# Prefetch of second-phase inputs during the drain of the first phase, with a reordered second-phase SBUF layout and a copy-based gate split on VectorE

A Trainium2 kernel in raw Bass, reviewed for correctness before it was run.

## The reference

~~~python
import numpy as np
import jax
import jax.numpy as jnp
def _softmax(x, axis=-1):
    return jax.nn.softmax(x, axis=axis)
def _gelu(x):
    return jax.nn.gelu(x, approximate=True)
def _silu(x):
    return jax.nn.silu(x)
def _sigmoid(x):
    return jax.nn.sigmoid(x)
def _layernorm(x, axis=-1, eps=1e-5):
    m = jnp.mean(x, axis=axis, keepdims=True)
    v = jnp.var(x, axis=axis, keepdims=True)
    return (x - m) / jnp.sqrt(v + eps)
def _scatter_add(tgt, idx, src, axis=0):
    return tgt.at[idx].add(src)
def _segment_sum(src, seg, n):
    return jax.ops.segment_sum(src, seg, n)
kernel_name = 'mk_conv_preact_d1_conv_nchw256_7822c6'
def setup_inputs(seed: int = 0):
    np.random.seed(seed)
    _w = jnp.asarray
    def _rec_inputs():
        import jax
        import jax.numpy as jnp
        _gk = jax.random.key(seed)
        x = -8.268e-05 + 0.9999 * jax.random.normal(jax.random.fold_in(_gk, 1), (64, 256, 56, 56), jnp.float32)
        return x
    x = _rec_inputs()
    def _L0_conv_setup():
        import jax, jax.numpy as jnp
        import numpy as np
        from jax import lax
        T = 8
        EPS = 1e-05
        def _branch(x5, w, g, b, axis):
            y = jnp.moveaxis(x5, axis, 1)
            p = jnp.stack([y.max(axis=1), y.mean(axis=1)], axis=1)
            z = lax.conv_general_dilated(p, w, window_strides=(1, 1, 1), padding=[(1, 1), (1, 1), (1, 1)], dimension_numbers=('NCDHW', 'OIDHW', 'NCDHW'))
            mu = z.mean()
            var = ((z - mu) ** 2).mean()
            z = (z - mu) * lax.rsqrt(var + EPS) * g + b
            gate = jax.nn.sigmoid(z)
            return x5 * jnp.moveaxis(gate, 1, axis)
        key = jax.random.key(seed)
        ks = jax.random.split(key, 5)
        x = jax.random.normal(ks[0], (64, 256, 56, 56), jnp.float32)
        def w(k):
            return jax.random.normal(k, (1, 2, 3, 3, 3), jnp.float32) * 0.19
        return {'x': x, 'w_str': w(ks[1]), 'w_sr': w(ks[2]), 'w_trh': w(ks[3]), 'w_trw': w(ks[4]), 'gamma': jnp.ones((4,), jnp.float32), 'beta': jnp.zeros((4,), jnp.float32)}
    _L0_conv_all = _L0_conv_setup()
    _L0_conv_in = {k: v for k, v in _L0_conv_all.items() if k in ('w_str', 'w_sr', 'w_trh', 'w_trw', 'gamma', 'beta', )}
    del _L0_conv_all
    return {
        "x": x,
        "L0_conv_w_str": _L0_conv_in["w_str"],
        "L0_conv_w_sr": _L0_conv_in["w_sr"],
        "L0_conv_w_trh": _L0_conv_in["w_trh"],
        "L0_conv_w_trw": _L0_conv_in["w_trw"],
        "L0_conv_gamma": _L0_conv_in["gamma"],
        "L0_conv_beta": _L0_conv_in["beta"],
    }
def reference(x, L0_conv_w_str, L0_conv_w_sr, L0_conv_w_trh, L0_conv_w_trw, L0_conv_gamma, L0_conv_beta):
    import jax
    import jax.numpy as jnp
    def _L0_conv_ref(x, w_str, w_sr, w_trh, w_trw, gamma, beta):
        import jax, jax.numpy as jnp
        import numpy as np
        from jax import lax
        T = 8
        EPS = 1e-05
        def _branch(x5, w, g, b, axis):
            y = jnp.moveaxis(x5, axis, 1)
            p = jnp.stack([y.max(axis=1), y.mean(axis=1)], axis=1)
            z = lax.conv_general_dilated(p, w, window_strides=(1, 1, 1), padding=[(1, 1), (1, 1), (1, 1)], dimension_numbers=('NCDHW', 'OIDHW', 'NCDHW'))
            mu = z.mean()
            var = ((z - mu) ** 2).mean()
            z = (z - mu) * lax.rsqrt(var + EPS) * g + b
            gate = jax.nn.sigmoid(z)
            return x5 * jnp.moveaxis(gate, 1, axis)
        bn, c, h, w_ = x.shape
        B = bn // T
        x5 = x.reshape(B, T, c, h, w_)
        y1 = _branch(x5, w_str, gamma[0], beta[0], 2)
        y2 = _branch(x5, w_sr, gamma[1], beta[1], 1)
        y3 = _branch(x5, w_trh, gamma[2], beta[2], 3)
        y4 = _branch(x5, w_trw, gamma[3], beta[3], 4)
        out = 0.25 * (y1 + y2 + y3 + y4)
        return out.reshape(bn, c, h, w_)
    def _gn(v, G=32, eps=1e-5):
        B_, C_, H_, W_ = v.shape
        g = v.reshape(B_, G, C_ // G, H_, W_)
        m = jnp.mean(g, axis=(2, 3, 4), keepdims=True)
        s = jnp.var(g, axis=(2, 3, 4), keepdims=True)
        return ((g - m) / jnp.sqrt(s + eps)).reshape(v.shape)
    def _ln_c(v, eps=1e-6):
        m = jnp.mean(v, axis=1, keepdims=True)
        s = jnp.var(v, axis=1, keepdims=True)
        return (v - m) / jnp.sqrt(s + eps)
    def _ln_t(v, eps=1e-5):
        m = jnp.mean(v, axis=-1, keepdims=True)
        s = jnp.var(v, axis=-1, keepdims=True)
        return (v - m) / jnp.sqrt(s + eps)
    def _to_tokens(v):
        B_, C_, H_, W_ = v.shape
        return v.reshape(B_, C_, H_ * W_).transpose(0, 2, 1)
    def _from_tokens(t, like):
        B_, C_, H_, W_ = like.shape
        return t.transpose(0, 2, 1).reshape(B_, C_, H_, W_)
    x = x + _L0_conv_ref(_gn(x), L0_conv_w_str, L0_conv_w_sr, L0_conv_w_trh, L0_conv_w_trw, L0_conv_gamma, L0_conv_beta)
    return x
_drawn_inputs = setup_inputs
def setup_inputs(seed=0):
    import zlib
    import numpy as np
    out = dict(_drawn_inputs(seed))
    spreads = {'L0_conv_gamma': (1.0, 0.6), 'L0_conv_beta': (0.0, 2.0)}
    factors = {'L0_conv_w_str': 45.564}
    for name, (base, spread) in spreads.items():
        noise = np.random.default_rng([zlib.crc32(name.encode()), seed]).standard_normal(out[name].shape)
        drawn = base * np.exp(spread * noise) if base else spread * noise
        out[name] = jnp.asarray(drawn.astype(out[name].dtype))
    for name, factor in factors.items():
        out[name] = (out[name] * factor).astype(out[name].dtype)
    return out
~~~

## The kernel before

This version passed the check below.

Parts that the change does not touch are left out, as marked.

~~~python
from contextlib import ExitStack
import numpy as np
import concourse.bass as bass
from concourse import mybir
F32 = mybir.dt.float32
BF16 = mybir.dt.bfloat16
ALU = mybir.AluOpType
ACT = mybir.ActivationFunctionType
AX = mybir.AxisListType
P = 128
T = 8
HALVES = 2
STEPS = HALVES * T
GROUP = 8
H = W = 56
HW = H * W
EPS_ = 1e-5
SLOTS = 4
ROWS = 4
AROWS = 24
FIRST, SECOND = -3, 3
CT = 29
NCT = -(-P * HALVES // CT)
CIN = CT + 2
KIN = CIN * 4
MOUT = CT * 4
MLAST = 4 * (P * HALVES - CT * (NCT - 1))
CPAD = CT * NCT + 2
# ... lines 29 to 32 left out
ODD = PL2 + W
# ... lines 34 to 38 left out
RING = {"2": RING2, "34": RING34, "1": RING1}
RB, CQ = 28, 4
NHB, NO = H // RB, W // CQ
BLK = RB * CQ
NBLK = NHB * NO
PER = NO // 2
NGRP = NBLK // PER
CH = 8 * W
CHUNKS = HW // CH
COLS = 32
G2 = -(-CHUNKS // 3)
TEAR = H * 2
def dims(base, offset, *pairs):
    return bass.AP(tensor=base.tensor, offset=base.offset + offset, ap=[list(base.ap[0])] + [list(p) for p in pairs])
def units_of_entry():
# ... lines 54 to 64 left out
def build(nc, x, w_str, w_sr, w_trh, w_trw, gamma, beta, k_sq, k_mask, k_mask1, k_kind, k_gate, k_sel, out):
    B = x.shape[0] // T
    xt = x.rearrange("(b t) (g c) h w -> b g t c (h w)", t=T, c=P)
    ot = out.rearrange("(b t) (g c) h w -> b g t c (h w)", t=T, c=P)
    ZC = B * T * HW // P
    units, unit_step = units_of_entry()
    NU = len(units)
    counted = [q for q in range(NU) if units[q][0] != "t"]
    ctx = ExitStack()
    with ctx:
        def sem(name):
            return ctx.enter_context(nc.semaphore(name))
        p2_d = nc.dram_tensor("p2_d", [B, CPAD, ROW2], F32)
        p34_d = nc.dram_tensor("p34_d", [B, CPAD, ROW34], F32)
        p1_d = nc.dram_tensor("p1_d", [B, NHB, T + 2, HW // NHB], F32)
        s1_d = nc.dram_tensor("s1_d", [B, T + 2, HW], F32)
        z2_d = nc.dram_tensor("z2_d", [B, CT * NCT, HW], F32)
        z34_d = nc.dram_tensor("z34_d", [B, CT * NCT, T * 2 * W], F32)
        z1_d = nc.dram_tensor("z1_d", [B, T, H, W], F32)
        g1_d = nc.dram_tensor("g1_d", [3, B * T * HW], BF16)
        st_d = nc.dram_tensor("st_d", [B, HALVES, P, 2 * T], F32)
        words = 212800 // 4
        S = ctx.enter_context(nc.sbuf_tensor("S", [P, words], F32))
        def taker(at, end):
            place = [at]
            def take(*shape, dt=F32):
                n = int(np.prod(shape))
                n = n if dt == F32 else n // 2
# ... lines 93 to 104 left out
        V = take(SLOTS, HW)
        IDN = take(P)
        GRP = take(3, P)
        ONES = take(P)
        EPS = take(1)
        CONST = take(2)
        GB = take(8)
        KG = take(24)
# ... lines 113 to 115 left out
        FIN = take(4, 4)
        FT = take(4, 4)
        FM = take(4, 2)
        FD = take(4, 2)
        FV = take(4)
        SCL = take(2, 4)
        common_end = used[0]
        ACC = take(HALVES, 2, 2 * PL2)
        HT = take(HW // 2)
        JUNK = take(HW, dt=BF16)
# ... lines 126 to 130 left out
        CM = take(HALVES, T * NBLK)
        CB = take(T * NBLK)
        CS = take(CH)
        PICK = take(2 * COLS - 1)
# ... lines 135 to 138 left out
        BAND = take(3, 9, MOUT)
        BAND1 = take(9, H)
        RM = take(HALVES, 2, T)
        SUM = take(2)
        CEN = take(2)
        SQ = take(2)
        ER = take(2)
        SG = take(2)
        NMR = take(2)
        MD = take(2, 2)
        take3, _ = taker(IN2B.offset, IN2B.offset + RING2 * IN2)
        MASK = take3(3, CT)
        MASK1 = take3(3, H)
        KIND = take3(8)
        WB = take3(4, 54)
        WK = take3(27)
        R9 = take3(3, 9, 3)
        RP = take3(3, 8, 3)
        TMP = take3(9 * H)
        take2, _ = taker(common_end, words)
        AB = take2(2, HW)
        G2Z = take2(HW)
        G2F = take2(HW)
        G2P = take2(2, 3, HW, dt=BF16)
        SELR = take2(ROWS, HW, dt=BF16)
        G34Z = take2(T * 2 * W)
        G34F = take2(T * 2 * W)
        G34P = take2(2, 3, T * 2 * W, dt=BF16)
        GT = take2(2, 3, P, dt=BF16)
        IDB = take2(P, dt=BF16)
        RM2 = take2(2, 2, T)
        R4 = take2(2, T)
        take4, _ = taker(AB.offset, AB.offset + 2 * HW)
        Z1F = take4(ZC)
        Z1P = take4(3, ZC, dt=BF16)
        PS = ctx.enter_context(nc.psum_tensor("PS", [P, 8, 512], F32))
        SUMS, STAT, CONV = 4, 5, 6
        consts_in = sem("consts_in")
        x_in = [sem(f"x_in{i}") for i in range(SLOTS)]
        zeros_up = sem("zeros_up")
        pads_out = sem("pads_out")
        pool_init = sem("pool_init")
# ... lines 181 to 194 left out
        transposed = sem("transposed")
        c_summed = sem("c_summed")
        cs_up = sem("cs_up")
        maxed = sem("maxed")
        w_summed = sem("w_summed")
        t_summed = sem("t_summed")
        h_tree = sem("h_tree")
# ... lines 202 to 242 left out
        CONSTS = 16 * 12
        PADS = 16 * (2 * (1 + B) + 4)
# ... lines 245 to 248 left out
        def lagged(i, lag, first, last):
            return not (first and i < lag) and not (last and i >= lag)
        def run(eng, step):
            for i in range(STEPS):
                step(0, i, True, False)
            with eng.Fori(1, B) as b:
                for i in range(STEPS):
                    step(b, i, False, False)
            for i in range(STEPS):
                step(B, i, False, True)
        def placed(b, i):
            found = [(b - 1 - unit_step[q] // STEPS, q, *units[q]) for q in range(NU) if unit_step[q] % STEPS == i]
            return [u for u in found if not isinstance(u[0], int) or 0 <= u[0] < B]
        def place(b, i, k):
            return placed(b, i)[k:k + 1]
        def late(b, i):
            return place(b, i - 1, 1) if i else place(b - 1, STEPS - 1, 1)
        def q_of(kind, u):
            return units.index((kind, u))
        def frame_slot(t):
            return t % 2, (t + 1) // 2
        def pooled(g, kind, t, branch):
            p, q = frame_slot(t)
            return P34[:, g, (kind * 2 + p) * 2 + branch, q * W:(q + 1) * W]
        def plane(g, kind):
            return dims(ACC, (g * 2 + kind) * 2 * PL2, (ODD, 2), (W, H // 2), (1, W))
        def tile_rows(slot):
            return V[:, slot, :].rearrange("p (q e w) -> p e q w", e=2, w=W)
        def blocks(slot, k):
            return dims(V[:, slot, :], k // NO * RB * W + k % NO, (NO, BLK))
        def over_c(g, t, k):
            return dims(CM, (g * T + t // 4 * 4) * NBLK + (k // NO * 4 + t % 4) * NO + k % NO, (1, PER))
        def split_gates(eng, ops, e, g):
            eng.wait_ge(g2_up, e + 1)
            eng.wait_ge(g34_up, e + 1)
            k = 9 * e
            for full, rest, parts in ((G2F, G2Z, G2P[:, g]), (G34F, G34Z, G34P[:, g])):
                zero = dims(CONST, 0, (0, full.shape[-1]))
                ops.tensor_tensor(parts[:, 0, :], full, zero, ALU.add).then_inc(split, 1)
                eng.wait_ge(split, k + 1)
                ops.tensor_tensor(rest, full, parts[:, 0, :], ALU.subtract).then_inc(split, 1)
                eng.wait_ge(split, k + 2)
                ops.tensor_tensor(parts[:, 1, :], rest, zero, ALU.add).then_inc(split, 1)
                eng.wait_ge(split, k + 3)
                ops.tensor_tensor(parts[:, 2, :], rest, parts[:, 1, :], ALU.subtract).then_inc(split, 1)
                k = k + 4
            eng.wait_ge(rm_in, (e + 1) * 16)
            ops.tensor_tensor(R4[:, g, :], RM2[:, g, 1, :], dims(CONST, 1, (0, T)), ALU.mult).then_inc(split, 1)
        block = ctx.enter_context(nc.Block())
        @block.sync
        def _(sp):
            small = [(IDN, k_sq[:, 0, :]), (GRP, k_sq[:, 1:4, :]), (MASK[0:KIN], k_mask),
                     (MASK1[0:2 * H], k_mask1), (KIND, k_kind),
                     (KG, k_gate),
                     (GB[:, 0:4], gamma.rearrange("(o n) -> o n", o=1).broadcast_to([P, 4])),
# ... lines 304 to 306 left out
            def pads():
                zero = ACC[:, 1].rearrange("p k n -> p (k n)")
                sp.wait_ge(zeros_up, 1)
                for d, n in ((p2_d, ROW2), (p34_d, ROW34)):
                    sp.dma_start(d[:, 0, :], zero[0:B, 0:n]).then_inc(pads_out, 16)
                    for b in range(B):
                        sp.dma_start(d[b, P * HALVES + 1:CPAD, :],
                                     zero[0:CPAD - P * HALVES - 1, 0:n]).then_inc(pads_out, 16)
                for tt in (0, T + 1):
                    sp.dma_start(p1_d[:, :, tt, :].rearrange("b h n -> (b h) n"),
                                 zero[0:NHB * B, 0:HW // NHB]).then_inc(pads_out, 16)
                    sp.dma_start(s1_d[:, tt, :], zero[0:B, 0:HW]).then_inc(pads_out, 16)
            def unit_in(e, kind, u):
                if kind == "t":
                    return
                ring = RING[kind]
                if u >= ring:
# ... lines 324 to 339 left out
            def unit_store(e, q, kind, u):
                sp.wait_ge(unit_out, e * NU + q + 1)
                if kind == "2":
                    ct, kc = u // 2, u % 2
                    rows = z2_d[e, CT * ct:CT * (ct + 1), :].rearrange("c (j n) -> (c j) n", j=4)
                    sp.dma_start(rows[:, kc * N2:(kc + 1) * N2], Z2B[0:MOUT, u % RING2, :]).then_inc(z2_out[u % RING2], 16)
                elif kind == "34":
# ... lines 347 to 351 left out
                else:
                    m = T // 2 * NO
                    for th in range(2):
                        for hb in range(NHB):
                            rows = p1_d[e, hb, 1 + T // 2 * th:1 + T // 2 * (th + 1), :].rearrange(
                                "t (o n) -> (t o) n", o=NO)
                            src = P1T[hb * m:(hb + 1) * m, th * BLK:(th + 1) * BLK]
                            sp.dma_start(rows, src).then_inc(p1_out, 16)
            def units_in(b, i):
                for e, q, kind, u in placed(b, i) if i < STEPS else placed(b + 1, 0):
                    unit_in(e, kind, u)
            def step1(b, i, first, last):
                if i + 1 == FIRST % STEPS and not last:
                    if not first:
                        sp.wait_ge(unit_mm, b * NU - sum(k >= i for k in unit_step))
                    sp.wait_ge(p2_out[0], (b + 1) * 16)
                    sp.wait_ge(p34_out[0], (b + 1) * 16)
                    sp.wait_ge(pads_out, PADS)
                    assert all(units[q][0] == "1" for q in range(NU) if unit_step[q] >= i)
                if i + 1 == unit_step[q_of("1", 0)] and not first:
                    sp.wait_ge(p1_out, b * 64)
                    sp.wait_ge(s1_out, b * 16 * CHUNKS)
                for k in () if last else (0, 1) if i == 0 else (i + 1,) if i + 1 < STEPS else ():
                    slot, n = k % SLOTS, at(b, k)
                    if not (first and k < SLOTS):
                        sp.wait_ge(h_tree, 7 * (n - SLOTS + 1))
                        sp.wait_ge(maxed, n - SLOTS + 1)
                        sp.wait_ge(w_summed, n - SLOTS + 1)
                        sp.wait_ge(t_summed, n - SLOTS + 1)
                        sp.wait_ge(c_summed, n - SLOTS + 1)
                    sp.dma_start(V[:, slot, :], xt[b, k // T, k % T]).then_inc(x_in[slot], 16)
                if first and i == 0:
                    for dst, src in small:
                        sp.dma_start(dst, src).then_inc(consts_in, 16)
                if first and i == 2:
                    pads()
                if i + 1 != SECOND:
                    units_in(b, i + 1)
                g = {T + 2: 0, 2: 1}.get(i)
                if (g == 0 and not last) or (g == 1 and not first):
                    e = b if g == 0 else b - 1
                    n = at(e, T * (g + 1))
                    sp.wait_ge(h_tree, 7 * n)
                    sp.wait_ge(maxed, n)
                    sp.wait_ge(t_summed, n)
                    sp.wait_ge(w_summed, n)
                    sp.wait_ge(rm_up, n)
                    sp.dma_start(p2_d[e, 1 + P * g:1 + P * (g + 1), :],
                                 ACC[:, g].rearrange("p k n -> p (k n)")).then_inc(p2_out[g], 16)
                    sp.dma_start(p34_d[e, 1 + P * g:1 + P * (g + 1), :],
                                 P34[:, g].rearrange("p k n -> p (k n)")).then_inc(p34_out[g], 16)
                    sp.dma_start(st_d[e, g], RM[:, g].rearrange("p a n -> p (a n)")).then_inc(st_out[g], 16)
                for e, q, kind, u in placed(b, i - 1) if i else placed(b - 1, STEPS - 1):
                    unit_store(e, q, kind, u)
                if i + 1 == SECOND and not first:
                    e = b - 1
                    sp.wait_ge(cs_up, e + 1)
# ... lines 409 to 413 left out
                    sp.wait_ge(p34_out[1], (e + 1) * 16)
                    units_in(b, SECOND)
            run(sp, step1)
            for s in z2_out:
                sp.wait_ge(s, 16 * B * UNITS2 // RING2)
            for s in z34_out:
                sp.wait_ge(s, 16 * B * NCT // RING34)
            for s in z1_out:
                sp.wait_ge(s, 16 * B)
            for g in range(HALVES):
                sp.wait_ge(st_out[g], 16 * B)
            sp.wait_ge(unit_stat, B * len(counted))
            sp.wait_ge(unit_mm, B * NU)
            sp.wait_ge(c_maxed, B * STEPS * NGRP)
            sp.wait_ge(p1_out, B * 64)
            sp.wait_ge(s1_out, B * 16 * CHUNKS)
            sp.dma_start(G2F[0:TEAR, :], k_sel).then_inc(sel_in, 16)
            sp.dma_start(Z1F, z1_d.rearrange("b t h w -> (b t h w)").rearrange("(p n) -> p n", p=P)).then_inc(z1_in, 16)
            g1_rows = g1_d.rearrange("s (n c) -> n s c", c=HW)
            def step2(b, i, first, last):
                n, g, t = at(b, i), i // T, i % T
                if not last and t == 0:
                    if later(b) or g:
                        sp.wait_ge(split, 9 * (b * HALVES + g))
                    sp.dma_start(G2Z, z2_d[b, P * g:P * (g + 1), :]).then_inc(z2_in, 16)
                    sp.dma_start(G34Z, z34_d[b, P * g:P * (g + 1), :]).then_inc(z34_in, 16)
                if not last and t == 2:
                    if not first:
                        sp.wait_ge(done, n - 10)
                    sp.dma_start(RM2[:, g].rearrange("p a n -> p (a n)"), st_d[b, g]).then_inc(rm_in, 16)
                if lagged(i, 10, first, last):
                    j = (i - 10) % STEPS
                    e = b if i >= 10 else b - 1
                    sp.wait_ge(done, n - 9)
                    sp.dma_start(ot[e, j // T, j % T], V[:, j % SLOTS, :]).then_inc(y_out[j % SLOTS], 16)
                if first and i == 7:
                    sp.wait_ge(g1_split, 1)
                    for s in range(3):
                        sp.dma_start(g1_d[s].rearrange("(p n) -> p n", p=P), Z1P[:, s, :]).then_inc(g1_out, 16)
                if lagged(i, 7, first, last):
                    j = (i - 7) % STEPS
                    e = b if i >= 7 else b - 1
                    if first and i == 7:
                        sp.wait_ge(g1_out, 48)
                        sp.wait_ge(sel_up, 1)
                    if not (first and i < 7 + ROWS):
                        sp.wait_ge(gates_mm, (n - 7 - ROWS + 1) * G2)
                    sp.dma_start(SELR[TEAR:TEAR + 3, j % ROWS, :], g1_rows[e * T + j % T]).then_inc(row_in[j % ROWS], 16)
                    if not (first and i < 11):
                        sp.wait_ge(y_out[j % SLOTS], (e * (STEPS // SLOTS) + j // SLOTS) * 16)
                    sp.dma_start(V[:, j % SLOTS, :], xt[e, j // T, j % T]).then_inc(y_in[j % SLOTS], 16)
            run(sp, step2)
            for s in y_out:
                sp.wait_ge(s, 16 * B * STEPS // SLOTS)
        @block.gpsimd
        def _(eng):
            nc.gpsimd.memset(ACC.rearrange("p a b n -> p (a b n)"), 0.0).then_inc(zeros_up, 1)
            nc.gpsimd.memset(CONST[:, 0:1], 0.0).then_inc(pool_init, 1)
            nc.gpsimd.memset(CONST[:, 1:2], 0.25).then_inc(pool_init, 1)
            eng.wait_ge(pool_init, 2)
            def step1(b, i, first, last):
                if not lagged(i, 2, first, last):
                    return
                j, n = (i - 2) % STEPS, at(b, i - 2)
                g, t = j // T, j % T
                v = V[:, j % SLOTS, :]
                k = 7 * n
                eng.wait_ge(v_up, n + 1)
                if not (first and i == 2):
                    eng.wait_ge(h_tree, k)
                nc.gpsimd.tensor_tensor(HT, v[:, 0:HW // 2], v[:, HW // 2:HW], ALU.add).then_inc(h_tree, 1)
                if t == 0:
                    if not first:
                        eng.wait_ge(p2_out[g], b * 16)
                        eng.wait_ge(p34_out[g], b * 16)
                    elif g:
                        eng.wait_ge(pads_out, PADS)
                    else:
                        eng.wait_ge(zeros_up, 1)
                    nc.gpsimd.tensor_tensor(plane(g, 1), tile_rows(j % SLOTS),
                                            dims(CONST, 0, (0, 2), (0, H // 2), (0, W)), ALU.add).then_inc(t_summed, 1)
                else:
                    eng.wait_ge(t_summed, n)
                    nc.gpsimd.tensor_tensor(plane(g, 1), plane(g, 1), tile_rows(j % SLOTS),
                                            ALU.add).then_inc(t_summed, 1)
                for rows in (14, 7, 3):
                    k = k + 1
                    eng.wait_ge(h_tree, k)
                    nc.gpsimd.tensor_tensor(HT[:, 0:rows * W], HT[:, 0:rows * W], HT[:, rows * W:2 * rows * W],
                                            ALU.add).then_inc(h_tree, 1)
                k = k + 1
                eng.wait_ge(h_tree, k)
                nc.gpsimd.tensor_tensor(HT[:, 0:W], HT[:, 0:W], HT[:, 6 * W:7 * W], ALU.add).then_inc(h_tree, 1)
                nc.gpsimd.tensor_tensor(HT[:, W:2 * W], HT[:, W:2 * W], HT[:, 2 * W:3 * W], ALU.add).then_inc(h_tree, 1)
                eng.wait_ge(h_tree, k + 2)
                nc.gpsimd.tensor_tensor(pooled(g, 1, t, 0), HT[:, 0:W], HT[:, W:2 * W], ALU.add).then_inc(h_tree, 1)
            run(eng, step1)
            def step2(b, i, first, last):
                g, t = i // T, i % T
                if last or t != 4 or (first and not g):
                    return
                e, n = b * HALVES + g, at(b, i)
                if not first:
                    eng.wait_ge(gates_mm, (n - 12) * G2)
                    eng.wait_ge(a_up, (n - 12) * G2)
                split_gates(eng, nc.gpsimd, e, g)
            run(eng, step2)
        @block.scalar
        def _(act):
            def unit(e, q, kind, u):
                act.wait_ge(unit_mm, e * NU + q + 1)
                src = PS[:, CONV + q % 2, :]
                if kind == "t":
                    for s in z1_out:
                        act.wait_ge(s, e * 16)
                    act.wait_ge(unit_stat, e * len(counted))
                    nc.scalar.copy(P1T[0:BLK, 0:2 * BLK], src[0:BLK, 0:2 * BLK]).then_inc(unit_out, 1)
                    return
                ring = RING[kind]
                outs = {"2": z2_out, "34": z34_out, "1": z1_out}[kind]
# ... lines 534 to 536 left out
                act.wait_ge(unit_stat, e * len(counted) + before)
                dst, m, width = {"2": (Z2B, MOUT, N2), "34": (Z34B, MOUT, 2 * N34), "1": (Z1B, H, T // 2 * W)}[kind]
                dst, src = dst[0:m, u % ring, :], src[0:m, 0:width]
                if kind == "1":
                    dst = dst.rearrange("p (t q o) -> p t o q", q=CQ, o=NO)
                    src = src.rearrange("p (t o q) -> p t o q", q=CQ, o=NO)
                nc.scalar.copy(dst, src).then_inc(unit_out, 1)
            act.wait_ge(dve_init, 1)
            def step1(b, i, first, last):
                n = at(b, i)
                if i == 2 and not first:
                    act.wait_ge(c_summed, at(b, 0))
                    if later(b - 1):
                        act.wait_ge(s1_out, (b - 1) * 16 * CHUNKS)
# ... lines 551 to 558 left out
                if not last:
                    slot, par = i % SLOTS, i % 2
                    act.wait_ge(x_in[slot], (b * (STEPS // SLOTS) + i // SLOTS + 1) * 16)
                    if not (first and i == 0):
                        act.wait_ge(squared, n)
                    nc.scalar.activation(JUNK, V[:, slot, :], ACT.Copy,
                                         accum_out=SUM[:, par:par + 1]).then_inc(summed, 1)
                    act.wait_ge(summed, n + 1)
                    nc.scalar.mul(CEN[:, par:par + 1], SUM[:, par:par + 1], -1.0 / (HW * W)).then_inc(centred, 1)
                for e, q, kind, u in late(b, i):
                    unit(e, q, kind, u)
# ... lines 570 to 573 left out
                if lagged(i, 2, first, last):
# ... lines 575 to 577 left out
                    if not (first and i == 2):
                        act.wait_ge(w_summed, m)
                    if t == 0 and not first:
                        act.wait_ge(p34_out[g], b * 16)
                    sums = pooled(g, 1, t, 1)
                    for h in range(AROWS):
                        ins = nc.scalar.activation(JUNK2[:, h, :], V[:, j % SLOTS, h * W:(h + 1) * W], ACT.Copy,
                                                   accum_out=sums[:, h:h + 1])
                    ins.then_inc(w_summed, 1)
                for e, q, kind, u in place(b, i, 0):
                    unit(e, q, kind, u)
# ... lines 589 to 599 left out
            gate(Z1F, Z1F, 0).then_inc(g1_up, 1)
            act.wait_ge(sel_up, 1)
            def step2(b, i, first, last):
                g, t = i // T, i % T
# ... lines 604 to 616 left out
                if not last and t == 2:
                    if later(b) or g:
                        act.wait_ge(split, 9 * e)
                    act.wait_ge(z2_in, (e + 1) * 16)
                    gate(G2F.rearrange("p (k j w) -> p j k w", j=4, w=W),
                         G2Z.rearrange("p (j k w) -> p j k w", j=4, w=W), 1).then_inc(g2_up, 1)
                    act.wait_ge(z34_in, (e + 1) * 16)
                    for s in range(2):
# ... lines 625 to 629 left out
        def _(dve):
# ... lines 631 to 646 left out
            def bands(branch):
# ... lines 648 to 657 left out
                for qo in range(3):
                    band = dims(BAND, (branch * 9 + qo * 3) * MOUT, (MOUT, 3), (4, CT), (1, 4))[0:KIN]
                    tmp = dims(TMP, 0, (MOUT, 3), (4, CT), (1, 4))[0:KIN]
                    for dc in range(3):
                        link(nc.vector.tensor_tensor(tmp if dc else band,
                                                     dims(MASK, dc * CT, (0, 3), (1, CT), (0, 4))[0:KIN],
                                                     dims(RP, dc * 24 + (4 - 2 * qo) * 3, (1, 3), (0, CT), (3, 4))[0:KIN],
                                                     ALU.mult))
                        if dc:
                            link(nc.vector.tensor_tensor(band, band, tmp, ALU.add))
            def bands1():
                weights(0, 5, 6)
                band = BAND1[0:2 * H].rearrange("p a b -> p (a b)")
                for dh in range(3):
                    link(nc.vector.tensor_tensor(
                        (TMP[0:2 * H] if dh else band).rearrange("p (a b c) -> p a b c", a=3, b=3),
                        dims(MASK1, dh * H, (0, 3), (0, 3), (1, H))[0:2 * H],
                        dims(WK, dh * 3, (9, 3), (1, 3), (0, H))[0:2 * H], ALU.mult))
                    if dh:
                        link(nc.vector.tensor_tensor(band, band, TMP[0:2 * H], ALU.add))
                nc.vector.memset(TMP[:, 0:1], 0.0).then_inc(bands_up, 1)
            def stat(e, q, kind, u):
                if kind == "t":
                    return
                dve.wait_ge(unit_out, e * NU + q + 1)
                if kind == "2":
                    ins = nc.vector.bn_stats(S2[0:MOUT, e, u, :], Z2B[0:MOUT, u % RING2, :])
                elif kind == "34":
                    for s in range(2):
                        ins = nc.vector.bn_stats(S34[0:MOUT, s, e, u, :], Z34B[0:MOUT, u % RING34, s * N34:(s + 1) * N34])
                else:
                    ins = nc.vector.bn_stats(S1[0:H, e, u, :], Z1B[0:H, u, :])
                ins.then_inc(unit_stat, 1)
            def step1(b, i, first, last):
                n = at(b, i)
                if first and 1 <= i <= 4:
                    bands(i - 1) if i < 4 else bands1()
                tile_here = lagged(i, 2, first, last)
                if tile_here:
                    j, m = (i - 2) % STEPS, at(b, i - 2)
                    g, t, slot = j // T, j % T, j % SLOTS
                    v = V[:, slot, :]
                    if t == 0 and not first:
                        dve.wait_ge(p34_out[g], b * 16)
                        dve.wait_ge(p2_out[g], b * 16)
                def over_channels(gr):
                    dve.wait_ge(transposed, m * NGRP + gr + 1)
                    nc.vector.tensor_reduce(over_c(g, t, gr * PER)[0:BLK],
                                            dims(PS[:, :, :], gr % 2 * 1024, (P, PER), (1, P))[0:BLK],
                                            AX.X, ALU.max).then_inc(c_maxed, 1)
                if i == 2 and not first:
# ... lines 709 to 717 left out
                if not last:
# ... lines 719 to 726 left out
                    nc.vector.scalar_tensor_tensor(out=ER[:, p0:p0 + 1], in0=MD[:, p0, 0:1], scalar=MD[:, p0, 0:1],
                                                   in1=SQ[:, p0:p0 + 1], op0=ALU.mult, op1=ALU.add).then_inc(e_up, 1)
                if tile_here:
                    if t == 0:
# ... lines 731 to 733 left out
                    else:
                        dve.wait_ge(maxed, m)
                        nc.vector.tensor_tensor(plane(g, 0), plane(g, 0), tile_rows(slot), ALU.max)
                    over_channels(2)
# ... lines 738 to 745 left out
                if tile_here:
                    nc.vector.tensor_reduce(pooled(g, 1, t, 1)[:, AROWS:H],
                                            v[:, AROWS * W:HW].rearrange("p (h w) -> p h w", w=W), AX.X, ALU.add).then_inc(maxed, 1)
                    over_channels(3)
            run(dve, step1)
            dve.wait_ge(unit_stat, B * len(counted))
            full = 6 * (UNITS2 - 2)
            link(nc.vector.bn_aggr(FIN[0:H, 0, 0:2], S1[0:H].rearrange("p a b c -> p (a b c)")))
            link(nc.vector.bn_aggr(FIN[0:MOUT, 1, 0:2], dims(S2, 0, (6 * UNITS2, B), (1, full))[0:MOUT]))
            link(nc.vector.bn_aggr(FIN[0:MLAST, 1, 2:4], dims(S2, full, (6 * UNITS2, B), (1, 12))[0:MLAST]))
            for s in range(2):
                at_s = s * B * NCT * 6
                link(nc.vector.bn_aggr(FIN[0:MOUT, 2 + s, 0:2], dims(S34, at_s, (6 * NCT, B), (1, 6 * NCT - 6))[0:MOUT]))
                link(nc.vector.bn_aggr(FIN[0:MLAST, 2 + s, 2:4],
                                       dims(S34, at_s + 6 * NCT - 6, (6 * NCT, B), (1, 6))[0:MLAST]))
            nc.vector.memset(TMP[:, 0:1], 0.0).then_inc(fin_up, 1)
            dve.wait_ge(fin_mm, 1)
            weight = KG[:, 0:16].rearrange("p (a b) -> p a b", a=4)
            link(nc.vector.tensor_tensor(FT, PS[:, STAT, 0:16].rearrange("p (a b) -> p a b", a=4), weight, ALU.mult))
            link(nc.vector.tensor_tensor(FM, FT[:, :, 0:2], FT[:, :, 2:4], ALU.add))
            link(nc.vector.tensor_tensor(FD, dims(FIN, 0, (4, 4), (2, 2)), dims(FM, 0, (2, 4), (0, 2)), ALU.subtract))
            link(nc.vector.tensor_tensor(FD, FD, FD, ALU.mult))
            nc.vector.tensor_tensor(FD, FD, KG[:, 16:24].rearrange("p (a b) -> p a b", a=4), ALU.mult).then_inc(fin_up, 1)
            dve.wait_ge(fin_mm, 2)
            link(nc.vector.tensor_tensor(FT[:, :, 0:2], PS[:, STAT, 16:24].rearrange("p (a b) -> p a b", a=4),
                                         dims(KG, 0, (4, 4), (2, 2)), ALU.mult))
            link(nc.vector.tensor_tensor(FV, FT[:, :, 0], FT[:, :, 1], ALU.add))
            nc.vector.tensor_tensor(FV, FV, FM[:, :, 1], ALU.add).then_inc(fin_up, 1)
            dve.wait_ge(fin_sg, 1)
            link(nc.vector.reciprocal(FT[:, 1, :], FT[:, 0, :]))
            link(nc.vector.tensor_tensor(SCL[:, 0, :], GB[:, 0:4], FT[:, 1, :], ALU.mult))
            link(nc.vector.tensor_tensor(FT[:, 2, :], FM[:, :, 0], SCL[:, 0, :], ALU.mult))
            nc.vector.tensor_tensor(SCL[:, 1, :], GB[:, 4:8], FT[:, 2, :], ALU.subtract).then_inc(scl_up, 1)
            dve.wait_ge(sel_in, 16)
            for a in range(ROWS):
                link(nc.vector.tensor_copy(SELR[0:TEAR, a, :], G2F[0:TEAR, :]))
            link(nc.vector.memset(GT[96:P, :, 0, :], 1.0))
            nc.vector.tensor_copy(IDB, IDN).then_inc(sel_up, 1)
            dve.wait_ge(g1_up, 1)
            link(nc.vector.tensor_copy(Z1P[:, 0, :], Z1F))
            link(nc.vector.tensor_tensor(Z1F, Z1F, Z1P[:, 0, :], ALU.subtract))
            link(nc.vector.tensor_copy(Z1P[:, 1, :], Z1F))
            nc.vector.tensor_tensor(Z1P[:, 2, :], Z1F, Z1P[:, 1, :], ALU.subtract).then_inc(g1_split, 1)
            dve.wait_ge(pool_init, 2)
            split_gates(dve, nc.vector, 0, 0)
            def step2(b, i, first, last):
                if lagged(i, 8, first, last):
                    j, m = (i - 8) % STEPS, at(b, i - 8)
                    dve.wait_ge(gt_mm, m + 1)
                    if not (first and i < 10):
                        dve.wait_ge(gates_mm, (m - 1) * G2)
                    nc.vector.tensor_copy(GT[0:TEAR, j % 2].rearrange("p a b -> p (a b)"),
                                          PS[0:TEAR, 7, 0:3 * P // 2].bitcast(BF16)).then_inc(gt_up, 1)
                if lagged(i, 9, first, last):
                    j, m = (i - 9) % STEPS, at(b, i - 9)
                    e = b if i >= 9 else b - 1
                    g, t, slot = j // T, j % T, j % SLOTS
                    v, mean = V[:, slot, :], RM2[:, g, 0, t:t + 1]
                    dve.wait_ge(y_in[slot], (e * (STEPS // SLOTS) + j // SLOTS + 1) * 16)
                    dve.wait_ge(rm_in, (e * HALVES + g + 1) * 16)
                    dve.wait_ge(a_up, (m + 1) * G2)
                    nc.vector.scalar_tensor_tensor(out=v, in0=v, scalar=mean, in1=AB[:, j % 2, :], op0=ALU.add,
                                                   op1=ALU.mult).then_inc(scaled, 1)
                    dve.wait_ge(scaled, m + 1)
# ... lines 810 to 812 left out
        def _(pe):
# ... lines 814 to 857 left out
            def step1(b, i, first, last):
# ... lines 859 to 862 left out
                def turn(gr):
# ... lines 864 to 882 left out
                    if gr == NGRP - 1:
                        ins.then_inc(c_summed, 1)
                def some(k):
                    for e, q, kind, u in place(b, i, k):
# ... lines 887 to 912 left out
            nc.tensor.matmul(PS[:, STAT, 16:24], ONES, FD.rearrange("p a b -> p (a b)"), start=True,
                             stop=True).then_inc(fin_mm, 1)
            pe.wait_ge(sel_up, 1)
            def step2(b, i, first, last):
                if lagged(i, 8, first, last):
                    j, m = (i - 8) % STEPS, at(b, i - 8)
                    e = b if i >= 8 else b - 1
                    g, t = j // T, j % T
                    pe.wait_ge(split, 9 * (e * HALVES + g + 1))
                    if not (first and i == 8):
                        pe.wait_ge(gt_up, m)
# ... lines 924 to 928 left out
                if lagged(i, 9, first, last):
# ... lines 930 to 932 left out
                    pe.wait_ge(gt_up, m + 1)
                    pe.wait_ge(row_in[j % ROWS], (e * (STEPS // ROWS) + j // ROWS + 1) * 16)
                    for gr in range(G2):
                        if not (first and i == 9 and gr < 2):
# ... lines 937 to 986 left out
def kernel(x, L0_conv_w_str, L0_conv_w_sr, L0_conv_w_trh, L0_conv_w_trw, L0_conv_gamma, L0_conv_beta):
# ... lines 988 to 994 left out
    for name, a in arrays:
        a = np.ascontiguousarray(a)
        feed[name] = a
        args.append(nc.dram_tensor(name, a.shape, mybir.dt.from_np(a.dtype), kind="ExternalInput").ap())
    out = nc.dram_tensor("out", x.shape, F32, kind="ExternalOutput").ap()
# ... lines 1000 to 1003 left out
~~~

## The change

The second phase used to start cold: its selector matrix, first four x tiles and first z2 block were fetched only after the first phase had fully drained. The change issues those loads in the last trip of the first phase, once the accumulator planes and the V slots are free, and builds SELR, GT and IDB there as well. To allow it, G2Z, G2F, GT, IDB and SELR are laid over ACC, which is idle by then, and an assert guards the fit. The first gate split on VectorE also uses `tensor_copy` in place of an add of zero.

~~~diff
--- before.py
+++ after.py
@@ -154,19 +154,20 @@
         WK = take3(27)
         R9 = take3(3, 9, 3)
         RP = take3(3, 8, 3)
         TMP = take3(9 * H)
-        take2, _ = taker(common_end, words)
-        AB = take2(2, HW)
+        take2, used2 = taker(common_end, words)
         G2Z = take2(HW)
         G2F = take2(HW)
+        GT = take2(2, 3, P, dt=BF16)
+        IDB = take2(P, dt=BF16)
+        SELR = take2(ROWS, HW, dt=BF16)
+        assert used2[0] <= ACC.offset + 4 * 2 * PL2
+        AB = take2(2, HW)
         G2P = take2(2, 3, HW, dt=BF16)
-        SELR = take2(ROWS, HW, dt=BF16)
         G34Z = take2(T * 2 * W)
         G34F = take2(T * 2 * W)
         G34P = take2(2, 3, T * 2 * W, dt=BF16)
-        GT = take2(2, 3, P, dt=BF16)
-        IDB = take2(P, dt=BF16)
         RM2 = take2(2, 2, T)
         R4 = take2(2, T)
         take4, _ = taker(AB.offset, AB.offset + 2 * HW)
         Z1F = take4(ZC)
@@ -277,19 +278,18 @@
         def blocks(slot, k):
             return dims(V[:, slot, :], k // NO * RB * W + k % NO, (NO, BLK))
         def over_c(g, t, k):
             return dims(CM, (g * T + t // 4 * 4) * NBLK + (k // NO * 4 + t % 4) * NO + k % NO, (1, PER))
-        def split_gates(eng, ops, e, g):
+        def split_gates(eng, copy, ops, e, g):
             eng.wait_ge(g2_up, e + 1)
             eng.wait_ge(g34_up, e + 1)
             k = 9 * e
             for full, rest, parts in ((G2F, G2Z, G2P[:, g]), (G34F, G34Z, G34P[:, g])):
-                zero = dims(CONST, 0, (0, full.shape[-1]))
-                ops.tensor_tensor(parts[:, 0, :], full, zero, ALU.add).then_inc(split, 1)
+                copy(parts[:, 0, :], full).then_inc(split, 1)
                 eng.wait_ge(split, k + 1)
                 ops.tensor_tensor(rest, full, parts[:, 0, :], ALU.subtract).then_inc(split, 1)
                 eng.wait_ge(split, k + 2)
-                ops.tensor_tensor(parts[:, 1, :], rest, zero, ALU.add).then_inc(split, 1)
+                copy(parts[:, 1, :], rest).then_inc(split, 1)
                 eng.wait_ge(split, k + 3)
                 ops.tensor_tensor(parts[:, 2, :], rest, parts[:, 1, :], ALU.subtract).then_inc(split, 1)
                 k = k + 4
             eng.wait_ge(rm_in, (e + 1) * 16)
@@ -367,8 +367,20 @@
                     sp.wait_ge(p2_out[0], (b + 1) * 16)
                     sp.wait_ge(p34_out[0], (b + 1) * 16)
                     sp.wait_ge(pads_out, PADS)
                     assert all(units[q][0] == "1" for q in range(NU) if unit_step[q] >= i)
+                if last and i == SECOND + 1:
+                    sp.wait_ge(h_tree, 7 * B * STEPS)
+                    sp.wait_ge(maxed, B * STEPS)
+                    sp.wait_ge(w_summed, B * STEPS)
+                    sp.wait_ge(t_summed, B * STEPS)
+                    sp.wait_ge(c_summed, B * STEPS)
+                    sp.dma_start(G2F[0:TEAR, :], k_sel).then_inc(sel_in, 16)
+                if last and SECOND + 2 <= i < SECOND + 2 + SLOTS:
+                    k = i - SECOND - 2
+                    sp.dma_start(V[:, k, :], xt[0, 0, k]).then_inc(y_in[k], 16)
+                if last and i == SECOND + 2 + SLOTS:
+                    sp.dma_start(G2Z, z2_d[0, 0:P, :]).then_inc(z2_in, 16)
                 if i + 1 == unit_step[q_of("1", 0)] and not first:
                     sp.wait_ge(p1_out, b * 64)
                     sp.wait_ge(s1_out, b * 16 * CHUNKS)
                 for k in () if last else (0, 1) if i == 0 else (i + 1,) if i + 1 < STEPS else ():
@@ -426,17 +438,16 @@
             sp.wait_ge(unit_mm, B * NU)
             sp.wait_ge(c_maxed, B * STEPS * NGRP)
             sp.wait_ge(p1_out, B * 64)
             sp.wait_ge(s1_out, B * 16 * CHUNKS)
-            sp.dma_start(G2F[0:TEAR, :], k_sel).then_inc(sel_in, 16)
             sp.dma_start(Z1F, z1_d.rearrange("b t h w -> (b t h w)").rearrange("(p n) -> p n", p=P)).then_inc(z1_in, 16)
             g1_rows = g1_d.rearrange("s (n c) -> n s c", c=HW)
             def step2(b, i, first, last):
                 n, g, t = at(b, i), i // T, i % T
                 if not last and t == 0:
                     if later(b) or g:
                         sp.wait_ge(split, 9 * (b * HALVES + g))
-                    sp.dma_start(G2Z, z2_d[b, P * g:P * (g + 1), :]).then_inc(z2_in, 16)
+                        sp.dma_start(G2Z, z2_d[b, P * g:P * (g + 1), :]).then_inc(z2_in, 16)
                     sp.dma_start(G34Z, z34_d[b, P * g:P * (g + 1), :]).then_inc(z34_in, 16)
                 if not last and t == 2:
                     if not first:
                         sp.wait_ge(done, n - 10)
@@ -458,11 +469,11 @@
                         sp.wait_ge(sel_up, 1)
                     if not (first and i < 7 + ROWS):
                         sp.wait_ge(gates_mm, (n - 7 - ROWS + 1) * G2)
                     sp.dma_start(SELR[TEAR:TEAR + 3, j % ROWS, :], g1_rows[e * T + j % T]).then_inc(row_in[j % ROWS], 16)
-                    if not (first and i < 11):
+                    if not (first and i < 7 + SLOTS):
                         sp.wait_ge(y_out[j % SLOTS], (e * (STEPS // SLOTS) + j // SLOTS) * 16)
-                    sp.dma_start(V[:, j % SLOTS, :], xt[e, j // T, j % T]).then_inc(y_in[j % SLOTS], 16)
+                        sp.dma_start(V[:, j % SLOTS, :], xt[e, j // T, j % T]).then_inc(y_in[j % SLOTS], 16)
             run(sp, step2)
             for s in y_out:
                 sp.wait_ge(s, 16 * B * STEPS // SLOTS)
         @block.gpsimd
@@ -508,16 +519,18 @@
                 eng.wait_ge(h_tree, k + 2)
                 nc.gpsimd.tensor_tensor(pooled(g, 1, t, 0), HT[:, 0:W], HT[:, W:2 * W], ALU.add).then_inc(h_tree, 1)
             run(eng, step1)
             def step2(b, i, first, last):
+                def add_zero(dst, src):
+                    return nc.gpsimd.tensor_tensor(dst, src, dims(CONST, 0, (0, src.shape[-1])), ALU.add)
                 g, t = i // T, i % T
                 if last or t != 4 or (first and not g):
                     return
                 e, n = b * HALVES + g, at(b, i)
                 if not first:
                     eng.wait_ge(gates_mm, (n - 12) * G2)
                     eng.wait_ge(a_up, (n - 12) * G2)
-                split_gates(eng, nc.gpsimd, e, g)
+                split_gates(eng, add_zero, nc.gpsimd, e, g)
             run(eng, step2)
         @block.scalar
         def _(act):
             def unit(e, q, kind, u):
@@ -691,8 +704,14 @@
             def step1(b, i, first, last):
                 n = at(b, i)
                 if first and 1 <= i <= 4:
                     bands(i - 1) if i < 4 else bands1()
+                if last and i == SECOND + 2:
+                    dve.wait_ge(sel_in, 16)
+                    for a in range(ROWS):
+                        link(nc.vector.tensor_copy(SELR[0:TEAR, a, :], G2F[0:TEAR, :]))
+                    link(nc.vector.memset(GT[96:P, :, 0, :], 1.0))
+                    nc.vector.tensor_copy(IDB, IDN).then_inc(sel_up, 1)
                 tile_here = lagged(i, 2, first, last)
                 if tile_here:
                     j, m = (i - 2) % STEPS, at(b, i - 2)
                     g, t, slot = j // T, j % T, j % SLOTS
@@ -775,20 +794,15 @@
             link(nc.vector.reciprocal(FT[:, 1, :], FT[:, 0, :]))
             link(nc.vector.tensor_tensor(SCL[:, 0, :], GB[:, 0:4], FT[:, 1, :], ALU.mult))
             link(nc.vector.tensor_tensor(FT[:, 2, :], FM[:, :, 0], SCL[:, 0, :], ALU.mult))
             nc.vector.tensor_tensor(SCL[:, 1, :], GB[:, 4:8], FT[:, 2, :], ALU.subtract).then_inc(scl_up, 1)
-            dve.wait_ge(sel_in, 16)
-            for a in range(ROWS):
-                link(nc.vector.tensor_copy(SELR[0:TEAR, a, :], G2F[0:TEAR, :]))
-            link(nc.vector.memset(GT[96:P, :, 0, :], 1.0))
-            nc.vector.tensor_copy(IDB, IDN).then_inc(sel_up, 1)
             dve.wait_ge(g1_up, 1)
             link(nc.vector.tensor_copy(Z1P[:, 0, :], Z1F))
             link(nc.vector.tensor_tensor(Z1F, Z1F, Z1P[:, 0, :], ALU.subtract))
             link(nc.vector.tensor_copy(Z1P[:, 1, :], Z1F))
             nc.vector.tensor_tensor(Z1P[:, 2, :], Z1F, Z1P[:, 1, :], ALU.subtract).then_inc(g1_split, 1)
             dve.wait_ge(pool_init, 2)
-            split_gates(dve, nc.vector, 0, 0)
+            split_gates(dve, nc.vector.tensor_copy, nc.vector, 0, 0)
             def step2(b, i, first, last):
                 if lagged(i, 8, first, last):
                     j, m = (i - 8) % STEPS, at(b, i - 8)
                     dve.wait_ge(gt_mm, m + 1)
~~~

## The check

The check is the build for the chip, then a run in the instruction-level simulator with its race detector on. The run must end, and the outputs must be finite and agree with the reference within bounds. The ways it can end:

A. it passes
B. a data race: two accesses to the same memory (SBUF, PSUM or DRAM) that nothing orders, a PSUM bank conflict among them
C. a semaphore race: a wait that different increments can meet, or an increment or clear that is not ordered with a wait and can change what the wait sees
D. deadlock or hang: instructions wait on each other for ever, whether the build finds the cycle, the simulator stops, or the run times out
E. NaN or inf turns up in an output or on the way
F. wrong values: finite, but they differ from the reference by more than the check allows
G. a read of memory that was never written or still holds another tile's data, or an access out of bounds
H. the build refuses the kernel: no space, an operand or instruction that the hardware rules do not allow, or a check of the builder such as low-precision accumulation
I. the chip stops the program with an error

## The review, before the run

**ACC reused early (highest risk).** `ODD = PL2 + W` and the `plane` pattern imply PL2 = 29·56 = 1624, so ACC is 8·1624 = 12992 words. G2Z + G2F + GT + IDB + SELR is 3136 + 3136 + 384 + 64 + 6272 = 12992. The assert holds exactly.

- The G2F load at last, i = 4 covers words 3136–6272, inside `ACC[:, 0]` (0–6496). The DMA that reads that half was waited on with `sp.wait_ge(p2_out[0], (b + 1) * 16)` at i = 12 of trip B−1.
- SELR, IDB and part of GT cover `ACC[:, 1]`, which the store at last, i = 2 reads. SP waits for `p34_out[1]` at the end of that step. The matching `p2_out[1]` wait is in omitted lines. It must be there, because the units issued next read p2_d.
- VectorE writes SELR only after `sel_in`, which comes from a DMA issued later on SP, so it inherits that order.
- The pads' reads of `ACC[:, 1]` are closed by `pads_out`. Pool and Vector writes are closed by `t_summed` and `maxed`.
- In trip B, lag 2 leaves tile work only at i = 0 and 1, so no tile work touches ACC afterwards.

**V slots.** Loads at i = 5..8 fill slots 0..3 from `xt[0, 0, k]`. The waits at i = 4 are the five used for normal slot reuse, at final counts (`7 * B * STEPS`, `B * STEPS`). The statistics readers precede `v_up`, hence `h_tree`.

**y_in counts.** The prefetch adds 16 to each slot. Step 2 now skips both the wait and the load for first, i < 11, which is exactly j = 0..3. Slot 0 is next loaded at j = 4 after `y_out[0]` ≥ 16, and VectorE's wait formula still matches.

**z2_in counts.** There is one prefetch, then one load per (b, g) under `if later(b) or g`. ScalarE's `(e + 1) * 16` is still met once per half.

**z2_d[0] read at last, i = 9, before SP's final z2_out waits.** ScalarE must wait on z2_out before reusing each Z2B slot. Its copies raise `unit_out`, and SP waits on that at every later store. Batch 0's stores are therefore ordered many trips earlier.

**Deadlock.** VectorE at last, i = 5 waits for `sel_in`. SP issues that load at i = 4, before that step's unit stores.

- SP's path there needs unit stores only through step 2, and ring-older `unit_stat` counts from VectorE steps already done.
- The tile counts were already awaited at i = 2, and c_summed is implied by `cs_up`. No cycle is visible.

**Moved buffers.** AB now starts on HT.

- Z1F is 1568 words, exactly HT, which was closed by `h_tree` before the Z1F DMA.
- Z1P lies over JUNK, JUNK2 and the start of P34. VectorE writes it after `g1_up`, and ScalarE raises that after `z1_in`, which follows all of SP's drain waits.
- G2P, G34Z, G34F and G34P are first written behind the same chain.
- The early `TMP[:, 0:1]` memset precedes any second-phase write of those words, through `fin_up` and later VectorE order.

**G2F, SELR and GT lifetime.** ScalarE overwrites G2F only after `act.wait_ge(sel_up, 1)`. Only rows 0..TEAR of the selector are read. The copies and the memset are chained by `link`, used only outside the dynamic loop.

**split_gates.** There are still 9 increments per half. `add_zero` uses `src.shape[-1]`, so its zero pattern fits both the HW and the T·2·W sources. `nc.vector.tensor_copy` from F32 to BF16 already makes Z1P, and the rounding is equivalent. CONST is still covered by `pool_init`.

**PSUM.** No PSUM access is added or moved.

The least trusted place is the SELR write over `ACC[:, 1]`, because its `p2_out[1]` wait is not shown. The new VectorE wait inside the drain comes next.

A 87%, B 5%, C 1%, D 3%, E 0.5%, F 1.5%, G 1%, H 0.8%, I 0.2%

Forecast: A.

## The result

The version passed the check.

## Which parts matter

Each of these was run through the same check:

- the change without its part at lines 438 to 464 (from `sp.dma_start(G2Z, z2_d[b, P * g:P * (g + 1), :]).then_inc(z2_in, 16)`) of the kernel before: failed with a data race ("RaceCondition: Single-core race (core 0) / WRITE(S) without proper synchronization with prior op WRITE(S) that updates z2_in to 16, but this WRITE only waited on z2_in >= 0. Both are SDMA packets (numbered per (queue, engine) ring, over the whole run, in the order their producers registered them): prior is packets on HWDGE queue of SP (qSPDynamicHW) engines 0,1,2,3,4,5,6,7,8,9,10,11,12,13,14,15 (#781 on engine 0); current is packets on HWDGE queue of SP (qSPDynamicHW) engines 0,1,2,3,4,5,6,7,8,9,10,11,12,13,14,15 (#801 on engine 0): same ring (engine 0),")

## Why

The change moves three loads into the drain of the first phase: the selector, the first four x tiles and the first z2 block. It lays the targets of the selector and the z2 block over ACC, with SELR, GT and IDB; the x tiles go to their V slots as before. It holds because ACC and those slots are dead by then, and because the old loads were taken out where the new ones were put in.

**One loader per buffer (settled by a run).** The prefetch `sp.dma_start(G2Z, z2_d[0, 0:P, :]).then_inc(z2_in, 16)` makes the first z2 load. In the second phase the G2Z load now sits under `if later(b) or g`, so b = 0, g = 0 loads nothing.

A run without this part, which also holds the narrowed V load, failed with a data race. A WRITE had waited only on `z2_in >= 0`, while a prior WRITE brings z2_in to 16, and both were on the SP queue. The two G2Z loads fit this: the prefetch, and the step 2 load of b = 0, g = 0, which has no `split` wait before it. The Trainium skill's page "DMA: Bandwidth & Descriptors" says that one queue does not order two DMAs; only a completion wait does. That run stopped at z2_in, so a second load of the V slots alone was not run.

**Counts.** z2_in gets one prefetch plus 2B − 1 loads, which is 2B, and `act.wait_ge(z2_in, (e + 1) * 16)` meets each in turn. Each `y_in` slot gets its first 16 from the prefetch. Step 2 skips first, i = 7 to 10, which is j = 0 to 3. Slot 0 is loaded again at j = 4, after `y_out[0]` reaches 16.

**Space over ACC.** G2Z 3136, G2F 3136, GT 384, IDB 64 and SELR 6272 make 12992 words. `assert used2[0] <= ACC.offset + 4 * 2 * PL2` passed in the build, so they fit. Had AB stayed first, its 6272 words would have pushed SELR past the limit and the assert would have stopped the build (not run).

**Who used ACC last.** In the last trip, tile work at lag 2 runs only at i = 0 and 1. At i = 4 SP waits for the final `h_tree`, `maxed`, `w_summed`, `t_summed` and `c_summed`. These close the pool and vector writes to ACC and are the five waits that already guarded V slot reuse. G2Z and G2F lie in `ACC[:, 0]`, whose store was awaited with `p2_out[0]` at i = 12 of trip B − 1. SELR, IDB and part of GT lie in `ACC[:, 1]`, stored at last, i = 2. VectorE writes them only after `sel_in`, which SP raises by a load issued later.

**Reads of z2_d[0].** The prefetch runs before SP's closing `z2_out` waits. It reads batch 0 only, stored many trips earlier.

**First split.** `tensor_copy` converts F32 to BF16 in place of the add of zero, as Z1P was already made, and each half still makes 9 increments.

**Not settled.** The wait on `p2_out[1]` and ScalarE's `z2_out` waits are taken to stand in lines left out. The clean race detector supports them, but no run removed them. The five waits at i = 4, the new layout and the copy were not run separately.

## On a chip

The pass does not show whether the early loads save time on a chip; nothing shown measures it. Nor does it show that `tensor_copy` from F32 to BF16 rounds on silicon like the add of zero; it shows outputs within the bounds in the simulator.

## The review in hindsight

The forecast was right. The deciding step was to lay the 12992 words against ACC and close each half by its own store wait: `p2_out[0]` for G2Z and G2F, and the SP order behind `sel_in` for SELR. Working out the slot and half counts did the rest.

The step on z2_in was right, and the run adds to it. The review writes "There is one prefetch, then one load per (b, g) under `if later(b) or g`" and treats it as a matter of counts. The run without that part was reported as an unordered double write, not as a wrong count. The code shows this: at b = 0, g = 0 step 2 has no `split` wait, so a load there would have had nothing to order it behind the prefetch.

The place it trusted least, SELR over `ACC[:, 1]`, was not tested by the run shown, beyond the pass itself.

## What to carry to other kernels

When a load is moved earlier, check that the old load of the same bytes is gone on exactly the trips the new one covers, and that no trip loads twice. Two DMA writes to the same bytes on one queue are not ordered by the queue; on the SP queue a completion wait must stand between them, as the run without the guard showed. After that, recount the semaphore over all trips, since the wait formulas stay as they were.
